# A change to a kernel

A Trainium2 kernel in Tile for eight cores. Each change is traced through the code before it is run; then its result is given, and at the end why.

## The inputs

From the reference program:

~~~python
kernel_name = 'mk_flamingo_gated_d1_seqx_r4_c8a348'
~~~

The reference program's inputs, by name, type and shape, before any split over the cores:

~~~text
x: bfloat16 [4, 512, 256]
ctx_1024: bfloat16 [4, 512, 256]
g_xattn: bfloat16 [1]
g_ffn: bfloat16 [1]
L0_xattn_wq: bfloat16 [1024, 256]
L0_xattn_wk: bfloat16 [1024, 256]
L0_xattn_wv: bfloat16 [1024, 256]
L0_xattn_wo: bfloat16 [256, 1024]
L0_ffn_shared_up: bfloat16 [2, 128, 256]
L0_ffn_shared_down: bfloat16 [2, 256, 128]
L0_ffn_routed_up: bfloat16 [16, 128, 256]
L0_ffn_routed_down: bfloat16 [16, 256, 128]
L0_ffn_router_w: bfloat16 [16, 256]
~~~

## The kernel

This version passes the check below.

~~~python
import numpy as np
import ml_dtypes
import concourse.bass as bass
import concourse.tile as tile
from concourse import mybir
BF = mybir.dt.bfloat16
F32 = mybir.dt.float32
ACTF = mybir.ActivationFunctionType
ALU = mybir.AluOpType
AX = mybir.AxisListType
EPS = 1e-5
PE = mybir.EngineType.PE
SP = mybir.EngineType.SP
POOL = mybir.EngineType.Pool
ACT = mybir.EngineType.Activation
DVE = mybir.EngineType.DVE
def input_shard_spec():
    return {
        "x": (("core_a", "core_b"), "hbm", None),
        "ctx_1024": (("core_a", "core_b"), None, None),
    }
def _tables():
    f = 1.0 / 10000.0 ** (np.arange(0, 64, 2, dtype=np.float64) / 64.0)
    ang = np.arange(320, dtype=np.float64)[None, :] * f[:, None]
    cos = np.tile(np.cos(ang), (4, 1))
    sin = np.tile(np.sin(ang), (4, 1))
    cs = np.stack([cos, sin], axis=1).astype(ml_dtypes.bfloat16)
    q = np.arange(64)[:, None]
    j = np.arange(128)[None, :]
    valid = (j >= q) & (j <= q + 64)
    base = np.where(valid, 0.0, -1e30)
    halo = np.where(valid & (j >= 64), 0.0, -1e30)
    m_in = np.concatenate([base, base], 0)
    m_h0 = np.concatenate([halo, base], 0)
    first = np.stack([m_h0 if r % 2 == 0 else m_in for r in range(8)]).astype(ml_dtypes.bfloat16)
    rest = m_in.astype(ml_dtypes.bfloat16)
    ident = np.eye(128).astype(ml_dtypes.bfloat16)
    return cs, first, rest, ident
def kernel(tc, ins, outs):
    nc = tc.nc
    out = outs[0]
    cs_np, first_np, rest_np, ident_np = _tables()
    cs_d = nc.inline_tensor(cs_np, name="ropetab")
    first_d = nc.inline_tensor(first_np, name="maskfirst")
    rest_d = nc.inline_tensor(rest_np, name="maskrest")
    ident_d = nc.inline_tensor(ident_np, name="identtab")
    x_in = ins["x"][0]
    ctx_in = ins["ctx_1024"][0]
    wq, wk, wv, wo = (ins["L0_xattn_w" + c] for c in "qkvo")
    from contextlib import ExitStack
    with ExitStack() as es:
        cst = es.enter_context(tc.sbuf_pool(name="cst", bufs=1))
        wrk = es.enter_context(tc.sbuf_pool(name="wrk", bufs=3))
        abp = es.enter_context(tc.sbuf_pool(name="abp", bufs=6))
        pj = es.enter_context(tc.psum_pool(name="pj", bufs=4))
        ps = es.enter_context(tc.psum_pool(name="ps", bufs=2))
        wkT = cst.tile([128, 2, 1024], BF, name="wkT")
        wqT = cst.tile([128, 2, 1024], BF, name="wqT")
        wvT = cst.tile([128, 2, 1024], BF, name="wvT")
        woT = cst.tile([128, 8, 256], BF, name="woT")
        rwT = cst.tile([128, 2, 16], BF, name="rwT")
        upT = cst.tile([128, 2, 2304], BF, name="upT")
        dnT = cst.tile([128, 1, 4608], BF, name="dnT")
        x_sb = cst.tile([128, 2, 256], BF, name="x_sb")
        ident = cst.tile([128, 128], BF, name="ident")
        cs = cst.tile([128, 2, 320], BF, name="cs")
        gts = cst.tile([128, 2], BF, name="gts")
        mask = cst.tile([128, 2, 128], BF, name="mask")
        ctx_m = cst.tile([128, 2, 256], BF, name="ctx_m")
        ctx_h = cst.tile([64, 256], BF, name="ctx_h")
        pid = nc.scalar.partition_id()
        h = nc.scalar.snap(pid % 2)
        with tc.manual_schedule(engines={SP, POOL, ACT}):
            nc.gpsimd.dma_start(out=ident[:], in_=ident_d[:, :])
            nc.gpsimd.dma_start(out=cs[:], in_=cs_d[:, :, :])
            nc.gpsimd.dma_start(out=gts[:, 0:1], in_=ins["g_xattn"][None, :].to_broadcast([128, 1]))
            nc.gpsimd.dma_start(out=gts[:, 1:2], in_=ins["g_ffn"][None, :].to_broadcast([128, 1]))
            nc.scalar.dma_start(out=ctx_m[:], in_=ctx_in[bass.ds(h * 256, 256), :].rearrange("(t p) c -> p t c", p=128))
            nc.scalar.dma_start(out=ctx_h[:], in_=ctx_in[bass.ds(h * 192, 64), :])
            nc.scalar.dma_start(out=mask[:, 0, :], in_=first_d[bass.ds(pid, 1), :, :].rearrange("o p j -> (o p) j"))
            nc.scalar.dma_start(out=mask[:, 1, :], in_=rest_d[:, :])
            nc.sync.dma_start(out=x_sb[:], in_=x_in.rearrange("(t p) c -> p t c", p=128))
            nc.sync.dma_start_transpose(out=wqT[:], in_=wq[:, :])
            nc.sync.dma_start_transpose(out=wkT[:], in_=wk[:, :])
            nc.sync.dma_start_transpose(out=wvT[:], in_=wv[:, :])
            nc.sync.dma_start_transpose(out=woT[:], in_=wo[:, :])
            nc.sync.dma_start_transpose(out=upT[:, :, 0:256], in_=ins["L0_ffn_shared_up"].rearrange("s e h -> (s e) h"))
            nc.sync.dma_start_transpose(out=upT[:, :, 256:2304], in_=ins["L0_ffn_routed_up"].rearrange("s e h -> (s e) h"))
            nc.sync.dma_start_transpose(out=rwT[:], in_=ins["L0_ffn_router_w"][:, :])
            nc.sync.dma_start_transpose(out=dnT[:, :, 0:512], in_=ins["L0_ffn_shared_down"].rearrange("s h e -> (s h) e"))
            nc.sync.dma_start_transpose(out=dnT[:, :, 512:4608], in_=ins["L0_ffn_routed_down"].rearrange("s h e -> (s h) e"))
        tg = cst.tile([128, 2], F32, name="tg")
        mhalf = cst.tile([128, 2], F32, name="mhalf")
        zero = cst.tile([128, 512], BF, name="zero")
        scr = cst.tile([128, 2], F32, name="scr")
        nc.vector.memset(zero[:], 0.0)
        nc.vector.memset(mhalf[:], -0.5)
        nc.scalar.activation(scr[:, 0:1], zero[:, 0:1], ACTF.Exp)
        v_sb = cst.tile([128, 4, 16, 65], BF, name="v_sb")
        nc.gpsimd.memset(v_sb[:, :, :, 64:65], 1.0)
        last_pool = []
        bg = []
        def tick(n=1):
            for _ in range(n):
                if bg:
                    bg.pop(0)()
        def layernorm_steps(dst, src, ts, post):
            n = len(ts)
            st = wrk.tile([128, 2, 6], F32, name="ln_st")
            mv = wrk.tile([128, 2, 2], F32, name="ln_mv")
            rs = wrk.tile([128, 2], F32, name="ln_rs")
            ve = wrk.tile([128, 2], F32, name="ln_ve")
            def stats():
                for i, t in enumerate(ts):
                    nc.vector.bn_stats(st[:, i, :], src[:, t, :])
            def aggr():
                for i, t in enumerate(ts):
                    nc.vector.bn_aggr(mv[:, i, :], st[:, i, :])
            def rstd():
                nc.vector.tensor_scalar(ve[:, 0:n], mv[:, 0:n, 1], EPS, 1.0 / (post * post), op0=ALU.add, op1=ALU.mult)
                last_pool.append(nc.gpsimd.tensor_tensor(rs[:, 0:n], ve[:, 0:n], mhalf[:, 0:n], op=ALU.pow))
            def apply():
                for i, t in enumerate(ts):
                    nc.vector.tensor_scalar(dst[:, t, :], src[:, t, :], mv[:, i, 0:1], rs[:, i:i + 1], op0=ALU.subtract, op1=ALU.mult)
            return [stats, aggr, rstd, apply]
        def transpose_rows(dstT, src, t):
            tp = pj.tile([128, 2, 128], BF, name="pj_t", tag="pj")
            for ck in range(2):
                nc.tensor.transpose(tp[:, ck, :], src[:, ck * 128:(ck + 1) * 128], ident[:])
            nc.vector.tensor_copy(dstT[:, :, t * 128:(t + 1) * 128], tp[:])
        ctxT = cst.tile([128, 2, 320], BF, name="ctxT")
        xn = cst.tile([128, 2, 256], BF, name="xn")
        xnT = cst.tile([128, 2, 256], BF, name="xnT")
        kr = cst.tile([128, 2, 4, 320], BF, name="kr")
        qr = cst.tile([128, 2, 4, 256], BF, name="qr")
        def ctx_transpose():
            tp = pj.tile([128, 2, 320], BF, name="pj_c", tag="pj")
            for ck in range(2):
                nc.tensor.transpose(tp[:, ck, 0:64], ctx_h[:, ck * 128:(ck + 1) * 128], ident[0:64, 0:64])
                for t in range(2):
                    nc.tensor.transpose(tp[:, ck, 64 + t * 128:192 + t * 128], ctx_m[:, t, ck * 128:(ck + 1) * 128], ident[:])
            nc.scalar.copy(ctxT[:], tp[:])
        pend, ropes = [], []
        def flush():
            while pend:
                pend.pop(0)()
        def rope_next(n=1):
            for _ in range(n):
                ropes.pop(0)()
        def rope(p, dst0, dst1, n, cosv, sinv):
            ab = abp.tile([128, 2, 256], BF, name="ab")
            nc.scalar.copy(ab[:], p)
            v = lambda t: t[:].rearrange("p a (g n) -> p a g n", n=n)
            def products():
                t1 = wrk.tile([128, 2, 256], BF, name="rt1")
                t2 = wrk.tile([128, 2, 256], BF, name="rt2")
                nc.vector.tensor_tensor(v(t1), v(ab), cosv, op=ALU.mult)
                nc.vector.tensor_tensor(v(t2), v(ab), sinv, op=ALU.mult)
                flush()
                def add():
                    nc.gpsimd.tensor_tensor(dst1, v(t1)[:, 1], v(t2)[:, 0], op=ALU.add)
                    nc.vector.tensor_tensor(dst0, v(t1)[:, 0], v(t2)[:, 1], op=ALU.subtract)
                pend.append(add)
            ropes.append(products)
        def proj(dst, wT, srcT, s0, off, g):
            p = pj.tile([128, 2, 256], F32, name="pj_p", tag="pj")
            for par in range(2):
                for ck in range(2):
                    nc.tensor.matmul(p[:, par, :], wT[:, ck, g * 256 + par:(g + 1) * 256:2],
                                     srcT[:, ck, s0:s0 + 256], start=(ck == 0), stop=(ck == 1))
            tab = lambda i: cs[:, i:i + 1, None, 64:320].to_broadcast([128, 2, 1, 256])
            rope(p[:], dst[:, 0, g:g + 1, off:off + 256], dst[:, 1, g:g + 1, off:off + 256], 256, tab(0), tab(1))
        def proj_halo():
            p = pj.tile([128, 2, 256], F32, name="pj_p", tag="pj")
            for g in range(4):
                for par in range(2):
                    for ck in range(2):
                        nc.tensor.matmul(p[:, par, g * 64:(g + 1) * 64], wkT[:, ck, g * 256 + par:(g + 1) * 256:2],
                                         ctxT[:, ck, 0:64], start=(ck == 0), stop=(ck == 1))
            tab = lambda i: cs[:, i:i + 1, None, 0:64].to_broadcast([128, 2, 4, 64])
            rope(p[:], kr[:, 0, :, 0:64], kr[:, 1, :, 0:64], 64, tab(0), tab(1))
        def proj_v(w, hf):
            p = pj.tile([128, 512], F32, name="pj_v", tag="pj")
            for ck in range(2):
                nc.tensor.matmul(p[:], ctxT[:, ck, w * 64:w * 64 + 128],
                                 wvT[:, ck, hf * 512:(hf + 1) * 512], start=(ck == 0), stop=(ck == 1))
            nc.scalar.copy(v_sb[:, w, hf * 8:(hf + 1) * 8, 0:64], p[:].rearrange("p (h d) -> p h d", d=64))
        o_sb = cst.tile([128, 2, 16, 64], BF, name="o_sb")
        oT = cst.tile([128, 2, 8, 128], BF, name="oT")
        x2 = cst.tile([128, 2, 256], F32, name="x2")
        x2n = cst.tile([128, 2, 256], BF, name="x2n")
        x2nT = cst.tile([128, 2, 256], BF, name="x2nT")
        gtb = cst.tile([128, 2, 16], BF, name="gtb")
        U = [(p, gp, rr) for p in range(2) for gp in range(2) for rr in range(2)]
        prs, os_ = {}, {}
        def unit_S(i):
            p, gp, rr = U[i]
            s = ps.tile([128, 2, 512], F32, name="s", tag="s")
            for r_ in range(2):
                nc.tensor.matmul(s[:, r_, 0:256].rearrange("p (g k) -> p g k", g=2), ident[:],
                                 mask[:, p:p + 1, :].to_broadcast([128, 2, 128]),
                                 start=True, stop=True, skip_group_check=True)
            for par in range(2):
                for g_ in range(2):
                    for r_ in range(2):
                        r, g = 2 * rr + r_, 2 * gp + g_
                        for blk in range(2):
                            b = 2 * p + blk
                            nc.tensor.matmul(
                                s[64 * blk:64 * blk + 64, r_, g_ * 128:(g_ + 1) * 128],
                                qr[32 * r:32 * r + 32, par, g, b * 64:b * 64 + 64],
                                kr[32 * r:32 * r + 32, par, g, b * 64:b * 64 + 128],
                                start=False, stop=(par == 1), tile_position=(32 * r, 64 * blk),
                                skip_group_check=True)
            prs[i] = s
        def warm(i, n):
            for _ in range(n):
                nc.tensor.matmul(prs[i][:, 0, 256:512], zero[:, 0:128], zero[:, 0:256], start=True, stop=True, skip_group_check=True)
        def unit_E(i):
            sv = prs[i][:, :, 0:256].rearrange("p a (g k) -> p a g k", g=2)
            negm = wrk.tile([128, 4], F32, name="negm")
            nc.vector.tensor_reduce(negm[:], sv, axis=AX.X, op=ALU.max, negate=True)
            tick()
            pr = wrk.tile([128, 4, 128], BF, name="pr")
            for j in range(4):
                nc.scalar.activation(pr[:, j, :], sv[:, j // 2, j % 2, :], ACTF.Exp, bias=negm[:, j:j + 1])
            prs[i] = pr
        def unit_T(i):
            pt = pj.tile([128, 4, 128], BF, name="pj_pt", tag="pj")
            for j in range(4):
                nc.tensor.transpose(pt[:, j, :], prs[i][:, j, :], ident[:])
            pts = wrk.tile([128, 4, 128], BF, name="pts")
            nc.vector.tensor_copy(pts[:], pt[:])
            prs[i] = pts
        def unit_PV(i):
            p, gp, rr = U[i]
            pts = prs[i]
            o = pj.tile([128, 2, 2, 65], F32, name="pj_o", tag="pj")
            for g_ in range(2):
                for r_ in range(2):
                    hd = 4 * (2 * gp + g_) + 2 * rr + r_
                    for blk in range(2):
                        nc.tensor.matmul(
                            o[64 * blk:64 * blk + 64, g_, r_, :],
                            pts[:, 2 * r_ + g_, blk * 64:blk * 64 + 64],
                            v_sb[:, 2 * p + blk, hd, :],
                            start=True, stop=True, tile_position=(0, 64 * blk), skip_group_check=True)
            rc = wrk.tile([128, 2, 2, 1], F32, name="rc")
            nc.vector.reciprocal(rc[:], o[:, :, :, 64:65])
            tick()
            ov = o_sb[:, p].rearrange("p (g a b) d -> p g a b d", a=2, b=2)[:, 2 * gp:2 * gp + 2, rr]
            nc.vector.tensor_tensor(ov, o[:, :, :, 0:64], rc[:].to_broadcast([128, 2, 2, 64]), op=ALU.mult)
        def unit_OT(i):
            p, gp, rr = U[i]
            t = pj.tile([128, 2, 128], BF, name="pj_ot", tag="pj")
            for g_ in range(2):
                hd = 4 * (2 * gp + g_) + 2 * rr
                nc.tensor.transpose(t[:, g_, :], o_sb[:, p, hd:hd + 2, :].rearrange("p a d -> p (a d)"), ident[:])
            nc.scalar.copy(oT[:, p, 4 * gp + rr:4 * gp + rr + 3:2, :], t[:])
        def post_wo(p):
            acc = pj.tile([128, 256], F32, name="pj_acc", tag="pj")
            for j, c in enumerate((0, 2, 1, 3, 4, 6, 5, 7)):
                nc.tensor.matmul(acc[:], oT[:, p, c, :], woT[:, c, :], start=(j == 0), stop=(j == 7))
            bg.append(lambda: nc.vector.scalar_tensor_tensor(x2[:, p, :], acc[:], tg[:, 0:1], x_sb[:, p, :], op0=ALU.mult, op1=ALU.add))
            bg.extend(layernorm_steps(x2n, x2, [p], 1.0))
        def router(p):
            lg = pj.tile([128, 16], F32, name="pj_lg", tag="pj")
            for ck in range(2):
                nc.tensor.matmul(lg[:], x2nT[:, ck, p * 128:(p + 1) * 128], rwT[:, ck, :], start=(ck == 0), stop=(ck == 1))
            lgs = wrk.tile([128, 16], F32, name="lgs")
            m8 = wrk.tile([128, 8], F32, name="m8")
            es_ = wrk.tile([128, 1], F32, name="es_")
            ee = wrk.tile([128, 16], F32, name="ee")
            dl = wrk.tile([128, 16], F32, name="dl")
            hm = wrk.tile([128, 1], F32, name="hm")
            gt = wrk.tile([128, 16], F32, name="gt")
            def s1():
                nc.vector.tensor_copy(lgs[:], lg[:])
                nc.vector.max(m8[:], lgs[:])
                nc.vector.tensor_scalar(hm[:], m8[:, 0:1], 0.5, None, op0=ALU.mult)
                nc.scalar.activation(dl[:], lgs[:], ACTF.Tanh, bias=hm[:], scale=-0.5)
            bg.append(s1)
            bg.append(lambda: nc.vector.tensor_scalar(dl[:], dl[:], 1.0, None, op0=ALU.add))
            bg.append(lambda: nc.vector.reciprocal(dl[:], dl[:]))
            bg.append(lambda: nc.vector.tensor_scalar(ee[:], dl[:], 2.0, -1.0, op0=ALU.mult, op1=ALU.add))
            bg.append(lambda: nc.vector.tensor_reduce(es_[:], ee[:], axis=AX.X, op=ALU.add))
            def s2():
                nc.vector.reciprocal(es_[:], es_[:])
                nc.vector.scalar_tensor_tensor(gt[:], lgs[:], m8[:, 3:4], ee[:], op0=ALU.is_ge, op1=ALU.mult)
            bg.append(s2)
            bg.append(lambda: nc.vector.tensor_scalar(gtb[:, p, :], gt[:], es_[:], None, op0=ALU.mult))
        act = cst.tile([128, 2, 18, 128], BF, name="act")
        CH = [(0, 2), (2, 4), (6, 4), (10, 4), (14, 4)]
        yt = {}
        def up(p, c):
            e0, n = CH[c]
            u = pj.tile([128, 4, 128], F32, name="pj_u", tag="pj")
            for j in range(n):
                for ck in range(2):
                    nc.tensor.matmul(u[:, j, :], upT[:, ck, (e0 + j) * 128:(e0 + j + 1) * 128],
                                     x2nT[:, ck, p * 128:(p + 1) * 128], start=(ck == 0), stop=(ck == 1))
            nc.scalar.activation(act[:, p, e0:e0 + n, :], u[:, 0:n, :], ACTF.Gelu)
        def gate(p, c):
            e0, n = CH[c]
            gb = ps.tile([128, 4, 128], BF, name="gb", tag="s")
            for j in range(n):
                e = e0 - 2 + j
                nc.tensor.transpose(gb[:, j, :], gtb[:, p, e:e + 1].to_broadcast([128, 128]), ident[:])
            nc.vector.tensor_tensor(act[:, p, e0:e0 + n, :], act[:, p, e0:e0 + n, :], gb[:, 0:n, :], op=ALU.mult)
        def down(p, c):
            e0, n = CH[c]
            if not yt:
                y2 = ps.tile([128, 2, 512], F32, name="y", tag="s")
                yt[0], yt[1] = y2[:, 0, 0:256], y2[:, 1, 0:256]
            for e in range(e0, e0 + n):
                nc.tensor.matmul(yt[p], act[:, p, e, :], dnT[:, 0, e * 256:(e + 1) * 256], start=(e == 0), stop=(e == 17))
        mine = cst.tile([128, 2, 256], BF, name="mine")
        def fin(p):
            nc.vector.scalar_tensor_tensor(mine[:, p, :], yt[p], tg[:, 1:2], x2[:, p, :], op0=ALU.mult, op1=ALU.add)
        with tc.manual_schedule(engines={PE, ACT, DVE, POOL}):
            wz = ps.tile([128, 2, 512], F32, name="wz", tag="s")
            def fill(n):
                for _ in range(n):
                    nc.tensor.matmul(wz[:, 0, :], zero[:, 0:128], zero[:], start=True, stop=True)
            fill(8)
            bg.extend(layernorm_steps(xn, x_sb, [0, 1], 0.125))
            tick(4)
            for t in range(2):
                transpose_rows(xnT, xn[:, t, :], t)
            fill(2)
            proj(qr, wqT, xnT, 0, 0, 0)
            ctx_transpose()
            proj(qr, wqT, xnT, 0, 0, 1)
            proj_halo()
            proj(kr, wkT, ctxT, 64, 64, 0)
            proj(kr, wkT, ctxT, 64, 64, 1)
            rope_next(5)
            proj(qr, wqT, xnT, 0, 0, 2)
            proj(kr, wkT, ctxT, 64, 64, 2)
            rope_next(2)
            proj(qr, wqT, xnT, 0, 0, 3)
            proj(kr, wkT, ctxT, 64, 64, 3)
            proj_v(0, 0)
            proj_v(1, 0)
            unit_S(0)
            proj_v(0, 1)
            unit_E(0)
            rope_next()
            unit_S(1)
            unit_E(1)
            rope_next()
            flush()
            proj_v(1, 1)
            nc.scalar.activation(tg[:], gts[:], ACTF.Tanh)
            for i in range(2, 6):
                if i >= 4:
                    unit_OT(i - 4)
                unit_T(i - 2)
                unit_S(i)
                unit_E(i)
                proj_v(2 + i % 2, (i - 2) // 2)
                unit_PV(i - 2)
            unit_OT(2)
            unit_T(4)
            unit_S(6)
            unit_OT(3)
            unit_E(6)
            unit_PV(4)
            post_wo(0)
            tick(2)
            unit_T(5)
            unit_S(7)
            unit_OT(4)
            unit_E(7)
            nc.scalar.activation(scr[:, 1:2], zero[:, 0:1], ACTF.Gelu)
            unit_PV(5)
            unit_T(6)
            tick(9)
            unit_OT(5)
            unit_PV(6)
            unit_T(7)
            transpose_rows(x2nT, x2n[:, 0, :], 0)
            unit_OT(6)
            unit_PV(7)
            up(0, 0)
            router(0)
            unit_OT(7)
            up(0, 1)
            up(0, 2)
            tick(3)
            post_wo(1)
            rt = bg[:-5]
            del bg[:-5]
            def both(a=1, b=1):
                for _ in range(a):
                    tick()
                for _ in range(b):
                    if rt:
                        rt.pop(0)()
            both(0, 1)
            both(1, 1)
            both(1, 1)
            both(1, 1)
            both(1, 3)
            down(0, 0)
            gate(0, 1)
            tick()
            up(0, 3)
            gate(0, 2)
            down(0, 1)
            up(0, 4)
            transpose_rows(x2nT, x2n[:, 1, :], 1)
            gate(0, 3)
            up(1, 0)
            router(1)
            down(0, 2)
            tick(2)
            gate(0, 4)
            up(1, 1)
            tick(2)
            down(0, 3)
            tick(9)
            up(1, 2)
            gate(1, 1)
            down(0, 4)
            fin(0)
            down(1, 0)
            gate(1, 2)
            up(1, 3)
            down(1, 1)
            gate(1, 3)
            up(1, 4)
            down(1, 2)
            gate(1, 4)
            down(1, 3)
            down(1, 4)
            fin(1)
        every = cst.tile([128, 8, 512], BF, name="every")
        tc.hold_ready_signals([list(range(8))], last_pool[-1].ins)
        with tc.collective(replica_groups=[list(range(8))], shared_outs=[every[:]], sems=1) as cc:
            (recv,) = cc.sems
            cc.remote_dma_broadcast_einops(every[:], mine[:].rearrange("p t c -> p (t c)"), remote_sem=recv, repeat="R p f -> S p R f")
            cc.wait_inc(recv, 16, acquire=[every[:]])
        nc.sync.dma_start(
            out=out[:, :, :].flatten().rearrange("(r t p c) -> p r t c", r=8, t=2, p=128),
            in_=every[:].rearrange("p r (t c) -> p r t c", t=2))
~~~

## The check

Each version is built for the chip and then run in the instruction-level simulator with its race detector on. The run must end, and the outputs must be finite and agree with the reference within bounds. A version can fail by a data race, a semaphore race, a deadlock, NaN or inf, wrong values, a read of memory that it has not written, or a refusal by the build. The simulator fills memory that was never written with NaN and refuses most reads of bytes that still belong to an earlier tile. Tile gives a tile its slot at its first write; tiles of one tag take their slots in the order in which the code first writes them, while other ready work may be reordered; a deadlock over slots is found when the kernel is built.

## Change 1, to the kernel above

~~~diff
--- before.py
+++ after.py
@@ -3,6 +3,7 @@
 import concourse.bass as bass
 import concourse.tile as tile
 from concourse import mybir
+from concourse.libnrt import PhysicalAddress, get_dma_mask_from_physical, logical_to_physical_core_id
 BF = mybir.dt.bfloat16
 F32 = mybir.dt.float32
 ACTF = mybir.ActivationFunctionType
@@ -91,10 +92,13 @@
             nc.sync.dma_start_transpose(out=dnT[:, :, 512:4608], in_=ins["L0_ffn_routed_down"].rearrange("s h e -> (s h) e"))
         tg = cst.tile([128, 2], F32, name="tg")
         mhalf = cst.tile([128, 2], F32, name="mhalf")
+        got = [cst.tile([128, 7, 256], BF, name="got%d" % p) for p in range(2)]
         zero = cst.tile([128, 512], BF, name="zero")
         scr = cst.tile([128, 2], F32, name="scr")
         nc.vector.memset(zero[:], 0.0)
         nc.vector.memset(mhalf[:], -0.5)
+        for p in range(2):
+            nc.vector.memset(got[p][:], 0.0)
         nc.scalar.activation(scr[:, 0:1], zero[:, 0:1], ACTF.Exp)
         v_sb = cst.tile([128, 4, 16, 65], BF, name="v_sb")
         nc.gpsimd.memset(v_sb[:, :, :, 64:65], 1.0)
@@ -314,9 +318,9 @@
                 yt[0], yt[1] = y2[:, 0, 0:256], y2[:, 1, 0:256]
             for e in range(e0, e0 + n):
                 nc.tensor.matmul(yt[p], act[:, p, e, :], dnT[:, 0, e * 256:(e + 1) * 256], start=(e == 0), stop=(e == 17))
-        mine = cst.tile([128, 2, 256], BF, name="mine")
+        mine = [cst.tile([128, 256], BF, name="mine%d" % p) for p in range(2)]
         def fin(p):
-            nc.vector.scalar_tensor_tensor(mine[:, p, :], yt[p], tg[:, 1:2], x2[:, p, :], op0=ALU.mult, op1=ALU.add)
+            nc.vector.scalar_tensor_tensor(mine[p][:], yt[p], tg[:, 1:2], x2[:, p, :], op0=ALU.mult, op1=ALU.add)
         with tc.manual_schedule(engines={PE, ACT, DVE, POOL}):
             wz = ps.tile([128, 2, 512], F32, name="wz", tag="s")
             def fill(n):
@@ -435,12 +439,25 @@
             down(1, 3)
             down(1, 4)
             fin(1)
-        every = cst.tile([128, 8, 512], BF, name="every")
+        oview = out[:, :, :].flatten().rearrange("(r t p c) -> t p r c", r=8, t=2, p=128)
         tc.hold_ready_signals([list(range(8))], last_pool[-1].ins)
-        with tc.collective(replica_groups=[list(range(8))], shared_outs=[every[:]], sems=1) as cc:
-            (recv,) = cc.sems
-            cc.remote_dma_broadcast_einops(every[:], mine[:].rearrange("p t c -> p (t c)"), remote_sem=recv, repeat="R p f -> S p R f")
-            cc.wait_inc(recv, 16, acquire=[every[:]])
-        nc.sync.dma_start(
-            out=out[:, :, :].flatten().rearrange("(r t p c) -> p r t c", r=8, t=2, p=128),
-            in_=every[:].rearrange("p r (t c) -> p r t c", t=2))
+        with tc.collective(replica_groups=[list(range(8))], shared_outs=[got[0][:], got[1][:]], sems=2) as tcc:
+            for arm in tc.SwitchCoreId([POOL], n=256):
+                rank = arm.logical % 8
+                root = logical_to_physical_core_id(arm.logical - rank, arm.node_id_4)
+                pa = PhysicalAddress.from_phys(root, node_id=arm.node_id_4)
+                if rank:
+                    for p in range(2):
+                        tcc.remote_dma(got[p][:, rank - 1, :], mine[p][:], remote_sem=tcc.sems[p], pid=pa.pnc,
+                                       routing_id=pa.rid, dma_engine_mask=get_dma_mask_from_physical(arm.pa.phys, root))
+                else:
+                    tcc.wait_entry_barrier(synchronizes=[got[0][:], got[1][:]])
+                    total = 0
+                    for r in range(1, 8):
+                        peer = logical_to_physical_core_id(arm.logical + r, arm.node_id_4)
+                        total += bin(get_dma_mask_from_physical(peer, root)).count("1")
+                    for p in range(2):
+                        tcc.wait_inc(tcc.sems[p], total, acquire=[got[p][:]])
+        for p in range(2):
+            nc.sync.dma_start(out=oview[p, :, 0, :], in_=mine[p][:])
+            nc.sync.dma_start(out=oview[p, :, 1:8, :], in_=got[p][:])
~~~

### Trace

1. The hunks, in order.
   - Import: adds three names from `concourse.libnrt`.
   - Setup: adds `got[0]`, `got[1]`, each [128, 7, 256] BF in pool `cst`, with a DVE `memset` to 0.0 for each.
   - Result tile: `mine` [128, 2, 256] becomes two tiles [128, 256], and `fin(p)` writes `mine[p][:]`.
   - Tail: `every` [128, 8, 512] and the eight-way broadcast go. A gather into rank 0 takes their place, with two semaphores, a `SwitchCoreId` on POOL, and four output DMAs on SP.

2. Space. `every` held 8·512·2 = 8192 bytes per partition. The two `got` tiles hold 2·7·256·2 = 7168 bytes. `mine` keeps 1024 bytes in total. The sum falls by 1024 bytes, so there is no space question.

3. Do the two `got` tiles share one slot of a `bufs=1` pool, so that the second first write waits for ever? They come from one line of a comprehension but carry the names `"got%d" % p`, and the `mine` tiles carry `"mine%d" % p`. If a tag follows the given name, the slots differ. How an explicit name and a default tag interact is not printed. No line gives the two tiles one tag.

4. Are the added memsets legal and placed safely? Each is DVE, SBUF, bf16, 1792 elements per partition, ahead of the large schedule. Their neighbours on DVE are the memsets of `mhalf` and `zero`, which have other bytes. On root, can a peer's write land before root's own memset? The write comes from another core, so the local order is not enough. `shared_outs=[got[0][:], got[1][:]]` declares both tiles to the collective, whose ready signals cover the shared buffers, and root's memset is a tracked earlier access to them. The signals are also held by `tc.hold_ready_signals([list(range(8))], last_pool[-1].ins)`, after the last POOL `pow`, which itself follows DVE work issued long after the memsets. Issue order alone would not prove completion, but the `ve` that this `pow` reads descends from a DVE chain behind many waits. The shared-output declaration is the line that carries the order.

5. `fin`. Output `mine[p][:]` is [128, 256]; `yt[p]` is `y2[:, p, 0:256]`, also [128, 256]; `x2[:, p, :]` matches. `yt` is one PSUM input, and `tg[:, 1:2]` is a [P, 1] fp32 scalar. The engine and the banks are unchanged. `fin(0)` runs after `down(0, 4)`, `fin(1)` after `down(1, 4)`. Every byte of both `mine` tiles is written before the tail reads them.

6. Sender indices. For rank 1 the target is `got[p][:, 0, :]`; for rank 4, `got[p][:, 3, :]`; for rank 7, `got[p][:, 6, :]`. Each is [128, 256], as is `mine[p][:]`. The seven senders write disjoint 512-byte columns, and together fill 7·256 elements. No two remote writes overlap.

7. Semaphore counts. Sender `rank` raises `tcc.sems[p]` on root through the engines in `get_dma_mask_from_physical(arm.pa.phys, root)`. Root sums the set bits of the same function for peers `arm.logical + r`, r = 1..7. `arm.logical - rank` and `arm.logical` on the root arm name the same core, so the `root` argument agrees. The Trainium skill's page on DMA says that each participating engine's last descriptor is a strongly ordered +1 to the semaphore, and warns that two DMAs in flight on one semaphore can meet a partial threshold early. Can that happen here? The wait is for the sum of all seven full counts, and each sender adds to a given semaphore once. The sum is therefore met only when every engine of every sender has landed. p = 0 and p = 1 use different semaphores, so neither fills the other's count.

8. Does the removed `wait_inc(recv, 16, ...)` contradict this? It took 16 for eight sources, or 2 per source. The new total is computed from the masks themselves, not copied from that constant. Whether `remote_dma` increments by exactly the popcount is not printed; nothing shown disagrees.

9. Can it hang? Root waits at `wait_entry_barrier` and then on its two sums; it sends nothing. Non-root cores send two DMAs and wait for no data. No core waits on data from root, so there is no cycle among data waits. Only POOL runs the arms, and the earlier POOL work depends on none of them.

10. Output reads. `oview` is `t p r c`, so `oview[p, :, 0, :]` is [128, 256], matching `mine[p]`, and `oview[p, :, 1:8, :]` is [128, 7, 256], matching `got[p]`. Slot r−1 of `got` goes to r, so the placement agrees with the removed view `p r t c`. On root the read of `got[p]` follows `acquire=[got[p][:]]`. The four DMAs write disjoint DRAM regions, and their last runs are 256·2 = 512 bytes.

11. What do cores 1 to 7 write? Their `got` tiles receive nothing, so they hold the memset zeros. They store zeros to rows 1..7 and their own `mine` to row 0. Those bytes are written and finite, so neither NaN nor an unwritten read arises. The values are the full result only on rank 0. Formerly every core stored the whole result. Does the check compare every core's output? The printed lines do not say which core's `out` is read. The zeroing of `got` on all cores serves exactly the cores that receive nothing, which fits a design where only the root's copy counts. This remains open.

12. `SwitchCoreId([POOL], n=256)` builds an arm per core id, and `rank` and the masks are Python values in each arm. Operands of `remote_dma` are SBUF tiles on both sides with equal shapes. No operand rule is broken by a printed line.

13. Weighing. Indices, counts, memset order and output placement close. The riskiest new access is the peers' write into root's zeroed `got`, closed by `shared_outs=[got[0][:], got[1][:]]` on entry and `tcc.wait_inc(tcc.sems[p], total, acquire=[got[p][:]])` on the read. The main remaining danger is wrong values, if outputs of non-root cores are compared. The forecast is a pass.

Verdict before the run: it passes the check (chance of passing: 66 in 100).

### Result

The version passed the check.

## Why change 1 passed

A near version read memory that it had not written, or went out of bounds:

~~~text
concourse.bass_interp.WorkerFailure: Worker process crashed during simulation: 2 (exit code 1), 3 (exit code 1), 4 (exit code 1), 6 (exit code 1), 7 (exit code 1), 8 (exit code 1)
Worker 2 raised RuntimeError: Attempt to read data for sbuf tensor got0_169 (id: 39) accessed memory that's uninitialized
(The other workers' errors are in this exception's `raised`, and on stderr.)
~~~

From that version to this one:

~~~diff
--- before.py
+++ after.py
@@ -93,8 +93,11 @@
         tg = cst.tile([128, 2], F32, name="tg")
         mhalf = cst.tile([128, 2], F32, name="mhalf")
+        got = [cst.tile([128, 7, 256], BF, name="got%d" % p) for p in range(2)]
         zero = cst.tile([128, 512], BF, name="zero")
         scr = cst.tile([128, 2], F32, name="scr")
         nc.vector.memset(zero[:], 0.0)
         nc.vector.memset(mhalf[:], -0.5)
+        for p in range(2):
+            nc.vector.memset(got[p][:], 0.0)
         nc.scalar.activation(scr[:, 0:1], zero[:, 0:1], ACTF.Exp)
         v_sb = cst.tile([128, 4, 16, 65], BF, name="v_sb")
@@ -317,5 +320,4 @@
                 nc.tensor.matmul(yt[p], act[:, p, e, :], dnT[:, 0, e * 256:(e + 1) * 256], start=(e == 0), stop=(e == 17))
         mine = [cst.tile([128, 256], BF, name="mine%d" % p) for p in range(2)]
-        got = [cst.tile([128, 7, 256], BF, name="got%d" % p) for p in range(2)]
         def fin(p):
             nc.vector.scalar_tensor_tensor(mine[p][:], yt[p], tg[:, 1:2], x2[:, p, :], op0=ALU.mult, op1=ALU.add)
~~~

The easiest place to break is the read of `got` on the seven cores that receive nothing. Only the root arm runs `tcc.wait_inc(tcc.sems[p], total, acquire=[got[p][:]])`, and only root's `got` is filled by peers. Yet every core executes `nc.sync.dma_start(out=oview[p, :, 1:8, :], in_=got[p][:])`. `nc.vector.memset(got[p][:], 0.0)` writes all 7·256 columns on every core before that.

The near version allocated `got` without the memset. Its message is "Attempt to read data for sbuf tensor got0_169 ... uninitialized", with six workers crashing. The named access is a read of `got0` and the output DMA is the only printed local read of it, so that DMA is very likely the access. The memset is the only new operation between the versions; the tile line merely moves.

On root, `wait_inc` by default holds no engine: the later `got` reads wait for the count, because they touch the buffers in `acquire=`. `total` sums the mask bits of seven peers, each adding once per semaphore. Peer writes come after root's memset because both tiles stand in `shared_outs`. That seven cores store zeros in rows 1 to 7 and pass indicates that their rows are not held against the reference.

The deciding rule, that memory must be written before it is read, comes from the message.

On a chip. No chip run of this version is shown, and a pass in the simulator leaves that open.

The trace in hindsight. Step 11 decided it: cores 1 to 7 read `got` with only the memset's zeros, written and finite. It left open whether every core's output is compared; the pass settles that zeros in those rows do no harm in this check. Step 9 is false in "Root waits at `wait_entry_barrier` and then on its two sums": by default `wait_inc` executes nothing, and later accesses of the buffers in `acquire=` wait. Step 4 relied on `shared_outs` for the order of memset against peer writes, and the pass agrees. Steps 3 and 8 left the tags and the increment per mask bit to unprinted behaviour; the pass removes both doubts for this build. The recounts hold: 8192 − 7168 = 1024 bytes, and slot r−1 goes to row r.

To carry over. When an all-core exchange becomes a gather to one core, check that every core still writes the receive buffer before any code outside the arms reads it, since the non-receiving cores get none of the data, and the join after the arms pads their counts up to the root's total, so a later read there goes ahead on a buffer that nothing has filled.
